# A change to a kernel

A Trainium2 kernel in raw Bass. Each change is traced through the code before it is run; then its result is given, and at the end why.

## The inputs

From the reference program:

~~~python
kernel_name = 'mk_hybrid_d2_jaxref_r8_579c6a'
~~~

The reference program's inputs, by name, type and shape:

~~~text
L0_attn_a_u: float32 [4, 1024, 128]
L0_attn_a_A_log: float32 [16]
L0_attn_a_x_proj_w: float32 [96, 128]
L0_attn_a_dt_proj_w: float32 [128, 64]
L0_attn_a_dt_proj_b: float32 [128]
L0_attn_a_D: float32 [128]
L0_attn_b_g1: float32 [128]
L0_attn_b_Wq: float32 [1024, 128]
L0_attn_b_Wkv: float32 [128, 128]
L0_attn_b_Wout: float32 [128, 1024]
L0_attn_b_g2: float32 [128]
L0_ffn_kernel: float32 [128, 128]
L0_ffn_bias: float32 [128]
L0_ffn_a: float32 [128, 16]
L0_ffn_b: float32 [16, 128]
L1_attn_a_Qw: float32 [128, 128]
L1_attn_a_Kw: float32 [128, 128]
L1_attn_a_Vw: float32 [128, 128]
L1_attn_b_Wqkv: float32 [384, 128]
L1_attn_b_bqkv: float32 [384]
L1_attn_b_Wo: float32 [128, 128]
L1_attn_b_bo: float32 [128]
L1_attn_b_wq: float32 [8]
L1_attn_b_wk: float32 [8]
L1_ffn_ln1_weight: float32 [128]
L1_ffn_ln1_bias: float32 [128]
L1_ffn_ln2_weight: float32 [128]
L1_ffn_ln2_bias: float32 [128]
L1_ffn_qkv_weight: float32 [256, 128]
L1_ffn_proj_weight: float32 [128, 128]
L1_ffn_router_weight: float32 [128, 8]
L1_ffn_moe_w1: float32 [8, 128, 512]
L1_ffn_moe_w2: float32 [8, 512, 128]
~~~

## The kernel

This version passes the check below. Parts that the changes do not touch are left out, as marked.

~~~python
from contextlib import ExitStack
import numpy as np
import concourse.bass as bass
from concourse import mybir
F32 = mybir.dt.float32
BF16 = mybir.dt.bfloat16
F16 = mybir.dt.float16
I32 = mybir.dt.int32
U32 = mybir.dt.uint32
ALU = mybir.AluOpType
ACT = mybir.ActivationFunctionType
AX = mybir.AxisListType
RMAX = bass.bass_isa.ReduceOp.max
P = 128
D = 128
BATCH, SEQ = 4, 1024
TOKENS = BATCH * SEQ
TILES = TOKENS // P
BTILES = SEQ // P
# ... lines 20 to 22 left out
class Chain:
    def __init__(self, eng, sem, base=0):
        self.eng, self.sem, self.base, self.n = eng, sem, base, 0
    def __call__(self, ins):
        ins.then_inc(self.sem, 1)
        self.n += 1
        self.eng.wait_ge(self.sem, self.base + self.n)
# ... lines 30 to 56 left out
    def sb(self, name, shape, dt=F32, ctx=None):
        return (ctx or self.ctx).enter_context(self.nc.sbuf_tensor(name, shape, dt))
# ... lines 59 to 67 left out
def load_stream(core, x):
    nc = core.nc
    loaded, made = core.sem("x_loaded"), core.sem("ident_made")
    with nc.Block() as block:
# ... lines 72 to 76 left out
        def _(pool):
            pool.memset(core.ident[:], 0.0).then_inc(made, 1)
            pool.wait_ge(made, 1)
            pool.affine_select(out=core.ident[:], in_=core.ident[:], compare_op=ALU.not_equal, fill=1.0, base=0,
# ... lines 81 to 107 left out
def stream_stats(core, name, src=None, twice=False):
# ... lines 109 to 128 left out
def normalise(dve, core, out, g, last_inc=None):
# ... lines 130 to 136 left out
        sb = lambda n, s, dt=F32: core.sb(f"{name}_{n}", s, dt, ctx)
# ... lines 138 to 152 left out
            @block.sync
            def _(sp):
                sp.dma_start(W[:], w).then_inc(loaded, 16)
                sp.dma_start(aT[:], a_t).then_inc(loaded, 16)
                sp.dma_start(B[:], b).then_inc(loaded, 16)
                for j in range(GT):
                    sp.dma_start(bias4[:, j, :], bias.rearrange("(o n) -> o n", o=1)).then_inc(loaded, 16)
            @block.gpsimd
            def _(pool):
                pool.memset(ones[:], 1.0).then_inc(ones_made, 1)
                pool.wait_ge(absmax, 1)
                pool.partition_all_reduce(top[:], amax[:], P, RMAX).then_inc(allmax, 1)
            @block.vector
            def _(dve):
                dve.sem_inc(added, 2)
                step = Chain(dve, chain)
                dve.wait_ge(loaded, 16 * 7)
                dve.tensor_reduce(amax[:], W[:], AX.X, ALU.max, apply_absolute_value=True).then_inc(absmax, 1)
                dve.wait_ge(allmax, 1)
                step(dve.reciprocal(inv[:], top[:]))
                step(dve.tensor_scalar(scale[:], top[:], 1.0 / 7.0, None, ALU.mult))
                step(dve.reciprocal(inv[:], scale[:]))
                step(dve.tensor_scalar(q[:], W[:], inv[:, 0:1], 12582912.0, ALU.mult, ALU.add))
                step(dve.tensor_scalar(q[:], q[:], 12582912.0, -8.0, ALU.subtract, ALU.max))
                step(dve.tensor_scalar(q[:], q[:], 7.0, scale[:, 0:1], ALU.min, ALU.mult))
                dve.wait_ge(ab_made, 1)
                dve.tensor_tensor(weff[:], q[:], pW[:], ALU.add).then_inc(weff_made, 1)
                def norm(g, u):
                    dve.wait_ge(turned, g + 1)
                    normalise(dve, core, nrm[:, u], g).then_inc(normed, 1)
                norm(0, 0)
                norm(1, 1)
                def body(g, u, last):
                    if follows(g, 2):
                        norm(g + 2, u)
                    dve.wait_ge(product, g + 3)
                    cols = bass.ds(g * GT * D, GT * D)
                    dve.tensor_tensor(flat[:, cols], flat[:, cols], pY[:, u, :], ALU.add).then_inc(added, 1)
                steps(dve, GROUPS, 2, 2, body)
            @block.tensor
            def _(pe):
                pe.sem_inc(turned, 2)
                pe.sem_inc(product, 2)
                pe.wait_ge(loaded, 16 * 7)
                pe.matmul(pW[:], aT[:], B[:], start=True, stop=True).then_inc(ab_made, 1)
                pe.wait_ge(ones_made, 1)
                pe.wait_ge(weff_made, 1)
                def turn(g, u):
                    pe.wait_ge(normed, g + 1)
                    pe.wait_ge(copied, g + 1)
                    for j in range(GT):
                        ins = pe.transpose(pT[:, u, bass.ts(j, P)], nrm[:, u, j, :], core.ident[:])
                    ins.then_inc(turned, 1)
                turn(0, 0)
                def body(g, u, last):
                    if not last:
                        turn(g + 1, 1 - u)
                    pe.wait_ge(copied, g + 3)
                    pe.wait_ge(added, g + 1)
                    pe.matmul(pY[:, u, :], ones[:], bias4[:], start=True, stop=False, skip_group_check=True)
                    for j in range(GT):
                        ins = pe.matmul(pY[:, u, bass.ts(j, P)], uT[:, u, bass.ts(j, P)], weff[:],
                                        start=False, stop=(j == GT - 1), skip_group_check=True)
                    ins.then_inc(product, 1)
                steps(pe, GROUPS, 2, 2, body)
            @block.scalar
            def _(act):
                act.sem_inc(copied, 2)
                def body(g, u, last):
                    act.wait_ge(turned, g + 3)
                    act.wait_ge(product, g + 1)
                    act.activation(uT[:, u, :], pT[:, u, :], ACT.Copy).then_inc(copied, 1)
                steps(act, GROUPS, 2, 0, body)
def scan_block(core, name, wbc, wdt, dtw, dtb, a_log, dvec):
    nc = core.nc
    NS = 16
    with ExitStack() as ctx:
        sb = lambda n, s, dt=F32: core.sb(f"{name}_{n}", s, dt, ctx)
        ps = lambda n, s: core.ps(f"{name}_{n}", s, F32, ctx)
        sem = lambda n: core.sem(f"{name}_{n}")
# ... lines 233 to 244 stand in the diff
                 "dt_made dt_copied z_made z_copied act_chain log_made pos_made delta_made du_made "
                 "b_made b_copied c_made multiplied da_made scanned weighted summed y_copied y_turned added").split()
        s = dict(zip(names, map(sem, names)))
        flat = core.X[:].rearrange("p t d -> p (t d)")
        H = SEQ // 2
        with nc.Block() as block:
            @block.sync
            def _(sp):
                sp.dma_start(Wbc[:], wbc).then_inc(s["loaded"], 16)
                sp.dma_start(Wdt[:], wdt).then_inc(s["loaded"], 16)
                sp.dma_start(Wz[:], dtw).then_inc(s["loaded"], 16)
                sp.dma_start(zbias[:], dtb.rearrange("(d o) -> d o", o=1)).then_inc(s["loaded"], 16)
                sp.dma_start(dcol[:], dvec.rearrange("(d o) -> d o", o=1)).then_inc(s["loaded"], 16)
# ... lines 258 to 267 stand in the diff
                    def body(n, u, last):
                        it = b * NS + n
                        pool.wait_ge(s["du_made"], b + 1)
                        pool.wait_ge(s["b_copied"], it + 2)
                        pool.wait_ge(s["scanned"], it + 1)
                        pool.tensor_tensor(dBu[:, u % 2, :], Bs[:, u % 2, :], du[:], ALU.mult).then_inc(s["multiplied"], 1)
                    steps(pool, NS, 4, 0, body)
            @block.vector
            def _(dve):
                dve.sem_inc(s["scanned"], 2)
                dve.sem_inc(s["weighted"], 1)
                dve.sem_inc(s["added"], 1)
                dve.wait_ge(s["loaded"], 16 * 6)
                dve.tensor_scalar(diagD[:], core.ident[:], dcol[:, 0:1], None, ALU.mult).then_inc(s["diag_made"], 1)
                with dve.Fori(0, BATCH) as b:
                    step = Chain(dve, s["chain"], b * 3)
                    for k in range(BTILES):
                        t = bass.ds(b * BTILES + k, 1)
                        ins = dve.tensor_scalar(nrm[:, k, :], core.X[:, t, :], core.rstd[:, t], core.shift[:, t],
                                                ALU.mult, ALU.add)
                    ins.then_inc(s["normed"], 1)
                    dve.wait_ge(s["hi_made"], b + 1)
                    dve.tensor_tensor(rest[:], pM[0:96, :], hi[:], ALU.subtract).then_inc(s["rest_made"], 1)
                    dve.wait_ge(s["rest_made"], b + 1)
                    step(dve.tensor_copy(mid[:], rest[:]))
                    step(dve.tensor_tensor(rest2[:], rest[:], mid[:], ALU.subtract))
                    dve.tensor_copy(bc3[0:32, :], hi[0:32, :])
                    dve.tensor_copy(bc3[32:64, :], mid[32:64, :])
                    dve.tensor_copy(bc3[64:96, :], rest2[64:96, :]).then_inc(s["split_made"], 1)
                    dve.wait_ge(s["z_copied"], b + 1)
                    step(dve.tensor_scalar(zpos[:], zc[:], 0.0, None, ALU.max))
                    dve.wait_ge(s["log_made"], b + 1)
                    dve.tensor_tensor(delta[:], zpos[:], zexp[:], ALU.add).then_inc(s["delta_made"], 1)
                    dve.wait_ge(s["delta_made"], b + 1)
                    dve.tensor_tensor(du[:], delta[:], uT[:], ALU.mult).then_inc(s["du_made"], 1)
                    def body(n, u, last):
                        it = b * NS + n
                        dve.wait_ge(s["da_made"], it + 1)
                        dve.wait_ge(s["multiplied"], it + 3)
                        dve.tensor_tensor_scan(state[:, u % 2, :], dA[:, u % 2, :], dBu[:, u % 2, :], 0.0, ALU.mult,
                                               ALU.add).then_inc(s["scanned"], 1)
                        dve.wait_ge(s["scanned"], it + 3)
                        dve.wait_ge(s["c_made"], it + 1)
                        dve.wait_ge(s["summed"], it + 1)
                        dve.tensor_tensor(yc[:, u % 2, :], state[:, u % 2, :], pC[:], ALU.mult).then_inc(s["weighted"], 1)
                    steps(dve, NS, 4, 0, body)
                    dve.wait_ge(s["y_turned"], b + 1)
                    cols = bass.ds(b * SEQ, SEQ)
                    dve.tensor_tensor(flat[:, cols], flat[:, cols], pM[:], ALU.add).then_inc(s["added"], 1)
            @block.scalar
            def _(act):
                act.wait_ge(s["loaded"], 16 * 6)
                act.activation(A[:], A[:], ACT.Exp).then_inc(s["a_made"], 1)
                act.wait_ge(s["a_made"], 1)
                act.activation(A[:], A[:], ACT.Copy, scale=-1.0).then_inc(s["a_made"], 1)
                act.wait_ge(s["a_made"], 2)
                act.sem_inc(s["b_copied"], 1)
                with act.Fori(0, BATCH) as b:
                    step = Chain(act, s["act_chain"], b * 2)
                    act.wait_ge(s["turned"], b + 1)
                    act.activation(uT[:], pM[:], ACT.Copy).then_inc(s["u_copied"], 1)
                    act.wait_ge(s["bc_made"], b + 1)
                    act.activation(hi[:], pM[0:96, :], ACT.Copy).then_inc(s["hi_made"], 1)
                    act.wait_ge(s["dt_made"], b + 1)
                    act.activation(dtT[0:64, :], pM[0:64, :], ACT.Copy).then_inc(s["dt_copied"], 1)
                    act.wait_ge(s["z_made"], b + 1)
                    act.activation(zc[:], pM[:], ACT.Identity, bias=zbias[:, 0:1]).then_inc(s["z_copied"], 1)
                    act.wait_ge(s["z_copied"], b + 1)
                    step(act.activation(zabs[:], zc[:], ACT.Abs))
                    step(act.activation(zexp[:], zabs[:], ACT.Exp, scale=-1.0))
                    act.activation(zexp[:], zexp[:], ACT.Ln, bias=1.0).then_inc(s["log_made"], 1)
                    def copy_b(n, u):
                        act.wait_ge(s["b_made"], b * NS + n + 1)
                        act.wait_ge(s["multiplied"], b * NS + n + 1)
                        act.activation(Bs[:, u % 2, :], pB[:], ACT.Copy).then_inc(s["b_copied"], 1)
                    copy_b(0, 0)
                    act.wait_ge(s["delta_made"], b + 1)
                    def body(n, u, last):
                        if follows(n, 1, NS):
                            copy_b(n + 1, u + 1)
                        act.wait_ge(s["scanned"], b * NS + n + 1)
                        act.activation(dA[:, u % 2, :], delta[:], ACT.Exp, scale=A[:, bass.ds(n, 1)]).then_inc(s["da_made"], 1)
                    steps(act, NS, 4, 4, body)
                    act.wait_ge(s["summed"], b * NS + NS + 2)
                    act.activation(yT[:], pY[:], ACT.Copy).then_inc(s["y_copied"], 1)
            @block.tensor
            def _(pe):
                halves = (slice(0, H), slice(H, SEQ))
                pe.sem_inc(s["summed"], 2)
                pe.wait_ge(s["loaded"], 16 * 6)
                pe.wait_ge(s["sel_made"], 4)
                pe.wait_ge(s["diag_made"], 1)
                with pe.Fori(0, BATCH) as b:
                    pe.wait_ge(s["normed"], b + 1)
                    pe.wait_ge(s["added"], b + 1)
# ... lines 363 to 380 left out
                    def spread_b(n):
                        pe.wait_ge(s["b_copied"], b * NS + n + 1)
                        for h in halves:
                            ins = pe.matmul(pB[:, h], sel[:, bass.ds(n, 1), :], bc3[:, h], start=True, stop=True)
                        ins.then_inc(s["b_made"], 1)
                    def spread_c(n):
                        pe.wait_ge(s["weighted"], b * NS + n + 1)
                        for h in halves:
                            ins = pe.matmul(pC[:, h], sel[:, bass.ds(n + NS, 1), :], bc3[:, h], start=True, stop=True)
# ... lines 390 to 393 left out
                    def body(n, u, last):
                        if follows(n, 2, NS):
# ... lines 396 to 398 left out
                        pe.wait_ge(s["weighted"], b * NS + n + 2)
# ... lines 400 to 403 left out
                    steps(pe, NS, 4, 4, body)
# ... lines 405 to 409 left out
def causal_mqa(core, name, g1, wq_t, wkv_t, wout_t, g2):
    nc = core.nc
    NH, DH = 16, 64
# ... lines 413 to 420 left out
    with ExitStack() as ctx:
        sb = lambda n, s, dt=F32: core.sb(f"{name}_{n}", s, dt, ctx)
# ... lines 423 to 428 left out
        nrm, uT = sb("nrm", [P, BTILES, D]), sb("uT", [P, SEQ])
# ... lines 430 to 432 left out
        kT = sb("kT", [P, 2, SEQ], F16)
# ... lines 434 to 485 left out
        FIRST, USES = len(first_uses), len(flat[False])
# ... lines 487 to 521 left out
        with nc.Block() as block:
# ... lines 523 to 530 left out
            def _(pool):
# ... lines 532 to 537 left out
                for half in range(2):
                    pool.affine_select(out=spread[:, half], in_=spread[:, half], compare_op=ALU.not_equal, fill=1.0,
                                       base=-64 * half, pattern=[[-1, 4], [-32, 2], [0, DH]], channel_multiplier=1)\
# ... lines 541 to 543 left out
                pool.affine_select(out=below[:], in_=below[:], compare_op=ALU.is_ge, fill=BELOW, base=0,
# ... lines 545 to 563 left out
            def _(act):
# ... lines 565 to 570 left out
                def turned(b, uses, base, n):
                    kind, qt, ahead, c = uses[n]
                    act.wait_ge(s["px_made"], base + n + 1)
# ... lines 574 to 607 left out
            def _(dve):
# ... lines 609 to 621 left out
                def side(uses, b, base, n, step):
# ... lines 623 to 625 left out
                    dve.wait_ge(s["px_made"], base + n + 1)
# ... lines 627 to 682 left out
                def row(b, last):
# ... lines 684 to 688 left out
                    base, n, h = FIRST + b * USES, 0, 0
                    for qt in range(NQ):
                        for k in range(2 * (qt + 1)):
                            if k % 2 == 1:
                                sum_even(b, qt, h - 1)
                            for key in slots[h]:
                                side(flat[last], b, base, n, step)
# ... lines 696 to 701 left out
                    for key in tail:
                        side(flat[last], b, base, n, step)
# ... lines 704 to 710 left out
            def _(pe):
# ... lines 712 to 715 left out
                def side(uses, b, base, n):
# ... lines 717 to 768 left out
                def row(b, last):
# ... lines 770 to 794 left out
                    base, n, h, late = FIRST + b * USES, 0, 0, []
# ... lines 796 to 798 left out
                    for qt in range(NQ):
# ... lines 800 to 802 left out
                        for kt in range(qt + 1):
                            for half in range(2):
# ... lines 805 to 808 left out
                                for key in slots[h]:
                                    side(flat[last], b, base, n)
# ... lines 811 to 816 left out
                    for key in tail:
                        side(flat[last], b, base, n)
# ... lines 819 to 835 left out
def causal_single(core, name, qw, kw, vw):
# ... lines 837 to 839 left out
    with ExitStack() as ctx:
        sb = lambda n, s, dt=F32: core.sb(f"{name}_{n}", s, dt, ctx)
# ... lines 842 to 845 left out
        nrm, uT, qT, kT, V = (sb(n, [P, SEQ]) for n in ("nrm", "uT", "qT", "kT", "V"))
        probs, pT = sb("probs", [P, 2, SEQ]), sb("pT", [P, SEQ])
        top, ntop, rowsum, inv = (sb(n, [P, NQ]) for n in ("top", "ntop", "rowsum", "inv"))
        pS, pT_, pO = ps("pS", [P, 2, SEQ]), ps("pTp", [P, SEQ]), ps("pO", [P, 2, 512])
# ... lines 850 to 852 left out
        with nc.Block() as block:
# ... lines 854 to 858 left out
            def _(pool):
                pool.memset(hide[:], 0.0).then_inc(s["hide_made"], 1)
                pool.wait_ge(s["hide_made"], 1)
                pool.affine_select(out=hide[:], in_=hide[:], compare_op=ALU.is_ge, fill=-1e30, base=0,
# ... lines 863 to 916 left out
            def _(pe):
# ... lines 918 to 921 left out
                with pe.Fori(0, BATCH) as b:
                    halves = (slice(0, 512), slice(512, SEQ))
# ... lines 924 to 977 left out
        self.core = core
# ... lines 979 to 1059 left out
        sb = lambda n, s, dt=F32: core.sb(f"{name}_{n}", s, dt, ctx)
# ... lines 1061 to 1358 left out
def routing(core, name, ex, logits, gate, slot_in, slot_out):
    nc, NE, CAP = core.nc, ex.NE, ex.CAP
    TE = TILES * NE
    with ExitStack() as ctx:
        sb = lambda n, s, dt=F32: core.sb(f"{name}_{n}", s, dt, ctx)
        before, ones = sb("before", [P, P]), sb("ones", [P, P])
# ... lines 1365 to 1368 left out
        p, hot1, hot2, sel, tmp, within = big
        tot, cum, one = sb("tot", [P, NE, TILES]), sb("cum", [P, NE, TILES]), sb("one", [P, TE])
# ... lines 1371 to 1377 left out
        with nc.Block() as block:
            @block.gpsimd
            def _(pool):
# ... lines 1381 to 1383 left out
                pool.affine_select(out=before[:], in_=before[:], compare_op=ALU.is_gt, fill=0.0, base=0,
                                   pattern=[[1, P]], channel_multiplier=-1).then_inc(consts, 1)
                pool.iota(e8i[:], [[1, NE]], base=0, channel_multiplier=0).then_inc(consts, 1)
                pool.iota(tri[:], [[1, 2], [2 * P, TILES]], base=ex.ROWS, channel_multiplier=2).then_inc(consts, 1)
# ... lines 1388 to 1392 left out
            def _(pe):
                pe.wait_ge(chosen, 1)
                pe.matmul(pB[:, 0:TE], before[:], sel[:].rearrange("p t e -> p (t e)"), start=True, stop=True)
                pe.matmul(pA[:, 0:TE], ones[:], sel[:].rearrange("p t e -> p (t e)"), start=True, stop=True)\
                  .then_inc(counted, 1)
            @block.vector
            def _(dve):
# ... lines 1400 to 1419 left out
                dve.tensor_tensor(sel[:], hot1[:], hot2[:], ALU.add).then_inc(chosen, 1)
# ... lines 1421 to 1432 left out
                step(dve.tensor_scalar(sel[:], within[:], float(CAP), None, ALU.is_lt))
                step(dve.tensor_tensor(within[:], within[:], erow(ebase), ALU.add))
                for c, hot in ((0, hot1), (1, hot2)):
                    step(dve.tensor_tensor(tmp[:], hot[:], sel[:], ALU.mult))
# ... lines 1437 to 1450 left out
        sb = lambda n, s, dt=F32: core.sb(f"{name}_{n}", s, dt, ctx)
# ... lines 1452 to 1542 left out
def full_attention(core, name, wqkv_t, bqkv, wo_t, bo, wq, wk):
    nc = core.nc
    NH, DH, SL, NP_ = 16, 8, 64, 8
# ... lines 1546 to 1550 left out
    with ExitStack() as ctx:
        sb = lambda n, s, dt=F32: core.sb(f"{name}_{n}", s, dt, ctx)
# ... lines 1553 to 1556 left out
        nrm, uT = sb("nrm", [P, BTILES, D]), sb("uT", [P, SEQ])
# ... lines 1558 to 1561 left out
        QT, KZ = sb("QT", [P, NP_, SEQ], BF16), sb("KZ", [P, 2, NP_, SEQ], BF16)
        QM = sb("QM", [P, 2, SEQ], BF16)
        PT = sb("PT", [P, 4, SEQ])
# ... lines 1565 to 1581 left out
        at = {key: n for n, key in enumerate(torder)}
# ... lines 1583 to 1910 left out
        core = Core(nc, ctx)
# ... lines 1912 to 1933 left out
def kernel(**inputs):
# ... lines 1935 to 1942 left out
    out = nc.dram_tensor("out", (BATCH, SEQ, D), F32, kind="ExternalOutput").ap()
    program(nc, given, out)
    return run_bass_kernel_spmd(nc, [arrays], core_ids=[0]).results[0]["out"]
~~~

## The check

Each version is built for the chip and then run in the instruction-level simulator with its race detector on. The run must end, and the outputs must be finite and agree with the reference within bounds. A version can fail by a data race, a semaphore race, a deadlock, NaN or inf, wrong values, a read of memory that it has not written, or a refusal by the build. The simulator fills memory that was never written with NaN and refuses most reads of bytes that still belong to an earlier tile. The race detector takes semaphore waits and drains, with what follows from them, as order. Queue order serves between TensorE's matmuls and transposes, except in the row-tile case below; on another engine it does not order a compute instruction's write after an earlier compute instruction's read, whatever the distance. It also counts as data races, when nothing orders them, two engines on one PSUM bank and 32-partition quadrant, reads included; two matmuls from different row tiles of one tiling mode into one bank and quadrant; and two Pool instructions in which different Q7 cores both read or both write the same 16 partitions, the cores being counted from each operand's start partition. A wait on an engine's compute instruction covers its earlier compute instructions. Most reads of SBUF or PSUM bytes last written under another tensor's name are refused, padding included.

## Change 1, to the kernel above

~~~diff
--- before.py
+++ after.py
@@ -233,12 +233,12 @@
         Wbc, Wdt, Wz = sb("Wbc", [D, 96]), sb("Wdt", [D, 64]), sb("Wz", [64, D])
         zbias, dcol, A = sb("zbias", [P, 1]), sb("dcol", [P, 1]), sb("A", [P, NS])
         diagD = sb("diagD", [P, P])
-        sel = sb("sel", [96, 2 * NS, P], BF16)
+        sel = sb("sel", [P, 2 * NS, P], BF16)
         nrm = sb("nrm", [P, BTILES, D])
         uT, dtT, zc, zabs, zexp, zpos = (sb(n, [P, SEQ]) for n in ("uT", "dtT", "zc", "zabs", "zexp", "zpos"))
         delta, du, yT = (sb(n, [P, SEQ]) for n in ("delta", "du", "yT"))
         hi, mid, rest, rest2 = sb("hi", [96, SEQ], BF16), sb("mid", [96, SEQ], BF16), sb("rest", [96, SEQ]), sb("rest2", [96, SEQ])
-        bc3 = sb("bc3", [96, SEQ], BF16)
+        bc3 = sb("bc3", [P, SEQ], BF16)
         dA, Bs, dBu, state, yc = (sb(n, [P, 2, SEQ]) for n in ("dA", "Bs", "dBu", "state", "yc"))
         pM, pB, pC, pY = (ps(n, [P, SEQ]) for n in ("pM", "pB", "pC", "pY"))
         names = ("loaded chain a_made sel_made diag_made normed turned u_copied bc_made hi_made rest_made split_made "
@@ -258,10 +258,11 @@
                 sp.dma_start(A[:], a_log.rearrange("(o n) -> o n", o=1).to_broadcast([P, NS])).then_inc(s["loaded"], 16)
             @block.gpsimd
             def _(pool):
+                pool.memset(bc3[96:P, :], 0.0)
                 pool.memset(sel[:], 0.0).then_inc(s["sel_made"], 1)
                 for k in range(3):
                     pool.wait_ge(s["sel_made"], k + 1)
-                    pool.affine_select(out=sel[:], in_=sel[:], compare_op=ALU.not_equal, fill=1.0, base=-32 * k,
+                    pool.affine_select(out=sel[0:96], in_=sel[0:96], compare_op=ALU.not_equal, fill=1.0, base=-32 * k,
                                        pattern=[[-1, 2 * NS], [0, P]], channel_multiplier=1).then_inc(s["sel_made"], 1)
                 pool.sem_inc(s["multiplied"], 2)
                 with pool.Fori(0, BATCH) as b:
~~~

### Trace

1. The diff, hunk by hunk.
- Hunk 1a: `sel` grows from [96, 32, 128] to [128, 32, 128], BF16, SBUF.
- Hunk 1b: `bc3` grows from [96, 1024] to [128, 1024], BF16, SBUF.
- Hunk 2a: new first Pool instruction `pool.memset(bc3[96:P, :], 0.0)`, with no increment of its own.
- Hunk 2b: `affine_select` now covers `sel[0:96]`; the unchanged `pool.memset(sel[:], 0.0)` now spans 128 partitions. Semaphore `sel_made` keeps its counts.
- Indirectly: `sel[:, bass.ds(n, 1), :]` and `bc3[:, h]` in `spread_b` and `spread_c` now contract over 128 partitions, into `pB` and `pC`.

2. Space. Bytes per partition are unchanged: `sel` 32 × 128 × 2 = 8192, `bc3` 1024 × 2 = 2048. The allocator reserves a tensor's bytes on all 128 partitions whatever its height, so no address moves.

3. Operand legality. The new memset has an SBUF target, which Pool may write. It starts at partition 96, a quadrant boundary, spans 32 partitions and ends at 127. The matmul becomes lhsT [128, 1, 128] by rhs [128, 512], both BF16 and both starting at partition 0, with output [128, 512] fp32, exactly one 2 KiB bank. Both operands have the same contraction height, 128, the height of the array.

4. Who writes the newly read bytes? `sel[96:128]`: `pool.memset(sel[:], 0.0)`, under the name `sel`. `bc3[96:128]`: the new memset, all 1024 columns, under the name `bc3`. The DVE copies write only `bc3[0:32]`, `bc3[32:64]` and `bc3[64:96]`, so partitions 96 to 127 are written once and stay zero for b = 0 to 3. No DVE write overlaps the Pool write.

5. Is PE's read of `bc3[96:128]` ordered after a memset that increments nothing? `sel_made` runs: `sel` memset 1, selects for k = 0, 1, 2 give 2, 3, 4. PE has `pe.wait_ge(s["sel_made"], 4)` before its `Fori`. The check states that a wait on an engine's compute instruction covers its earlier compute instructions, and the `bc3` memset is earlier on Pool than all four incrementing instructions. The first read (b = 0, n = 0), a middle one (b = 2, n = 7) and the last (b = 3, n = 15, `sel` index 31 in `spread_c`) all follow that wait.

6. The neighbours on Pool. The new memset is followed at once, with no wait, by `pool.memset(sel[:], 0.0)`. The Trainium skill, "GPSIMD Engine Reference", warns that consecutive Pool instructions are no barrier between the Q7 cores: each core starts the next instruction when its own share is done. The two write different tensors, so no byte is shared. The check has a further rule, however: two Pool instructions in which different cores both write the same 16 partitions are a race, with cores counted from each operand's start partition. The rule is stated in partitions, not bytes.

7. Counting the cores.
- `bc3[96:P]` starts at 96: partitions 96–111 fall to core 0, 112–127 to core 1.
- `sel[:]` starts at 0: partitions 96–111 fall to core 6, 112–127 to core 7.
Both instructions write. Partitions 96–111 are written by cores 0 and 6, partitions 112–127 by cores 1 and 7. Does anything order them? The `bc3` memset carries no `then_inc`, no drain follows it, and the first `pool.wait_ge(s["sel_made"], k + 1)` comes after the `sel` memset. The pair is unordered and meets the rule on every schedule. It arises only because `sel` now reaches partitions 96–127 and the new operand starts at 96.

8. The later Pool instructions. The select for k = 0 waits `sel_made` ≥ 1, which covers both memsets; k = 1 and k = 2 wait for 2 and 3. They touch partitions 0–95 with cores 0–5. `pool.tensor_tensor(dBu...)` comes after those waits too.

9. Values. With base −32k, multiplier 1 and pattern step −1, the fill lands where p − 32k − j = 0, j in 0..31: k = 0 gives partitions 0–31, k = 1 gives 32–63, k = 2 gives 64–95. That is the same set as before. Rows 96–127 add 0 × 0, finite, so `pB` and `pC` keep their values. No wait count changes, so no new deadlock appears. Lines 363 to 380, which hold the wait on `split_made` if PE has one, are left out.

10. Weighing. Space, legality, initialisation, the PE read and the values all close. One fault stands: the two opening memsets on Pool write partitions 96–127 from different Q7 cores with no wait between them. It occurs at the start of the scan block, before any matmul on `bc3`, and does not depend on timing. The forecast is a data race; the remaining doubt is only whether the detector applies the rule across two tensors, and its wording by partitions says it does.

Verdict before the run: it fails with a data race (chance of passing: 14 in 100).

### Result

The version failed with a data race.

~~~text
RaceCondition: Serialization hazard (Pool instruction with Q7 core 0 writing SBUF partitions 96-111 then Pool instruction with Q7 core 6 writing SBUF partitions 96-111): the earlier instruction is Pool instruction #9 and engine Pool is only synchronized with Pool instructions through #8 when the current instruction issues; two Q7 cores both reading, or both writing, the same 16 SBUF partitions at the same time can corrupt data and hang the Pool engine (seen on trn2 hardware). Make the Pool engine wait for the earlier instruction's completion before it issues the current one.
Earlier instruction:
I-230 :  PL Memset out=[dt.bfloat16@scan_bc3_set+98304:[[1024, 32], [1, 1024]]] mode=Const constant=0 
Current instruction:
I-231 :  PL Memset out=[dt.bfloat16@scan_sel_set:[[4096, 128], [1, 4096]]] mode=Const constant=0  update:S[scan_sel_made]++1
~~~

## Trying a fix

Step 7 found this: #9, I-230, is the `bc3[96:P]` memset with core 0 on 96-111; I-231 is the `sel` memset with core 6 there. Pool is synchronized only through #8. A completion wait can part them; reversing them lets `sel_made` serve without changing counts.

~~~diff
--- before.py
+++ after.py
@@ -259,6 +259,7 @@
             @block.gpsimd
             def _(pool):
+                pool.memset(sel[:], 0.0).then_inc(s["sel_made"], 1)
+                pool.wait_ge(s["sel_made"], 1)
                 pool.memset(bc3[96:P, :], 0.0)
-                pool.memset(sel[:], 0.0).then_inc(s["sel_made"], 1)
                 for k in range(3):
                     pool.wait_ge(s["sel_made"], k + 1)
~~~

The `bc3` memset now issues after the full `sel` memset completes. The selects that follow touch partitions 0-95 only, so they share no 16-partition group with it. PE's wait for 4 still covers it, and the first `dBu` product follows through `b_made` and `b_copied`. Counts and space stay unchanged. The remaining risk is a second fault in the left-out PE lines, now that the matmuls have 128 rows. Chance of passing: 93 in 100.

The patched version passed the check.

The run confirms that a completion wait between the two memsets removes the reported pair, and no second fault showed; a chip was not tried. The patch cures the fault and keeps both 128-partition shapes. It gives up only the overlap of the two memsets on the Q7 cores. The loop's first wait, for 1, now repeats the new one. No other printed place needs mending.

## Why change 1 failed

The rule that decides comes from the check: two cores may not both write the same 16 partitions at once, with cores counted from each operand's start partition, whatever tensors are written. Before the change the `sel` memset was the block's first Pool instruction, and its completion was waited for before the next one.

The Trainium skill, "GPSIMD Engine Reference", agrees that consecutive Pool instructions are no barrier between cores. The message says that such a pair can corrupt data and hang the Pool engine, as seen on trn2 hardware, so the hazard is one of the chip too.

The trace in hindsight. Step 7 decided it, and its pair is the one reported. The result settles the doubt of step 10: the detector applies the rule across two tensors. The second overlap, cores 1 and 7 on 112–127, is not named in the message; the same wait orders it in the patched version. Step 9 flagged the left-out lines for the `split_made` wait and rested nothing on them. The patched version keeps both shapes, and its pass bears out the matmul operands of step 3 and the values of step 9 in the simulator and agrees with step 2.

To carry over. When a Pool instruction is added, or the partitions of its operands change, count the Q7 cores from each operand's start for it and for the Pool instructions not ordered with it. If different cores both read or both write the same 16 partitions, even of different tensors, look for a semaphore wait or a drain that orders the two.
